# A change to a kernel

A Trainium2 kernel in Tile for eight cores. Each change is traced through the code before it is run; then its result is given, and at the end why.

## The reference

~~~python
import numpy as np
import jax
import jax.numpy as jnp
def _softmax(x, axis=-1):
    return jax.nn.softmax(x, axis=axis)
def _gelu(x):
    return jax.nn.gelu(x, approximate=True)
def _silu(x):
    return jax.nn.silu(x)
def _sigmoid(x):
    return jax.nn.sigmoid(x)
def _layernorm(x, axis=-1, eps=1e-05):
    m = jnp.mean(x, axis=axis, keepdims=True)
    v = jnp.var(x, axis=axis, keepdims=True)
    return (x - m) / jnp.sqrt(v + eps)
def _scatter_add(tgt, idx, src, axis=0):
    return tgt.at[idx].add(src)
def _segment_sum(src, seg, n):
    return jax.ops.segment_sum(src, seg, n)
kernel_name = 'mk_seq_postln_d1_jaxref_r4_f37549'
def setup_float32(seed: int=0):
    np.random.seed(seed)
    _w = jnp.asarray
    def _L0_attn_setup():
        import jax, jax.numpy as jnp
        import numpy as np
        B, T, H, DK, DV = (4, 512, 256, 256, 256)
        key = jax.random.key(0)
        ks = jax.random.split(key, 9)
        s = lambda fan_in: 1.0 / np.sqrt(fan_in)
        return {'y_all': jax.random.normal(ks[0], (B, T, H), dtype=jnp.float32), 'Wq': jax.random.uniform(ks[1], (H, DK), jnp.float32, -s(H), s(H)), 'bq': jax.random.uniform(ks[2], (DK,), jnp.float32, -s(H), s(H)), 'Wk': jax.random.uniform(ks[3], (H, DK), jnp.float32, -s(H), s(H)), 'bk': jax.random.uniform(ks[4], (DK,), jnp.float32, -s(H), s(H)), 'Wv': jax.random.uniform(ks[5], (H, DV), jnp.float32, -s(H), s(H)), 'bv': jax.random.uniform(ks[6], (DV,), jnp.float32, -s(H), s(H)), 'Wo': jax.random.uniform(ks[7], (DV, H), jnp.float32, -s(DV), s(DV)), 'bo': jax.random.uniform(ks[8], (H,), jnp.float32, -s(DV), s(DV))}
    _L0_attn_in = _L0_attn_setup()
    def _L0_ffn_setup():
        import jax, jax.numpy as jnp
        import numpy as np
        BLOCK = 16
        _GRID = jnp.array([0.0, 0.5, 1.0, 1.5, 2.0, 3.0, 4.0, 6.0], dtype=jnp.float32)
        _MID = jnp.array([0.25, 0.75, 1.25, 1.75, 2.5, 3.5, 5.0], dtype=jnp.float32)
        def fp4_quant_dequant(x):
            shape = x.shape
            xb = x.reshape(shape[:-1] + (shape[-1] // BLOCK, BLOCK))
            scale = jnp.max(jnp.abs(xb), axis=-1, keepdims=True) / 6.0
            scale = jnp.maximum(scale, jnp.float32(1e-12))
            xn = xb / scale
            idx = jnp.searchsorted(_MID, jnp.abs(xn))
            q = _GRID[idx] * jnp.sign(xn) * scale
            return q.reshape(shape)
        def fp4_linear(x, w):
            xq = fp4_quant_dequant(x)
            wq = fp4_quant_dequant(w)
            return jnp.einsum('bsk,nk->bsn', xq, wq)
        key = jax.random.key(0)
        k1, k2, k3, k4 = jax.random.split(key, 4)
        H, I = (256, 704)
        x = jax.random.normal(k1, (4, 1024, H), dtype=jnp.float32)
        w_gate = jax.random.normal(k2, (I, H), dtype=jnp.float32) * 0.02
        w_up = jax.random.normal(k3, (I, H), dtype=jnp.float32) * 0.02
        w_down = jax.random.normal(k4, (H, I), dtype=jnp.float32) * 0.02
        return {'x': x, 'w_gate': w_gate, 'w_up': w_up, 'w_down': w_down}
    _L0_ffn_in = _L0_ffn_setup()
    _d = {'L0_attn_y_all': _L0_attn_in['y_all'], 'L0_attn_Wq': _L0_attn_in['Wq'], 'L0_attn_bq': _L0_attn_in['bq'], 'L0_attn_Wk': _L0_attn_in['Wk'], 'L0_attn_bk': _L0_attn_in['bk'], 'L0_attn_Wv': _L0_attn_in['Wv'], 'L0_attn_bv': _L0_attn_in['bv'], 'L0_attn_Wo': _L0_attn_in['Wo'], 'L0_attn_bo': _L0_attn_in['bo'], 'L0_ffn_w_gate': _L0_ffn_in['w_gate'], 'L0_ffn_w_up': _L0_ffn_in['w_up'], 'L0_ffn_w_down': _L0_ffn_in['w_down']}
    _x0 = _d['L0_attn_y_all']
    _d['L0_attn_y_all'] = jax.random.normal(jax.random.fold_in(jax.random.key(0), 1), (8, 2048, 256), dtype=_x0.dtype)
    del _x0
    return _d
def reference_float32(L0_attn_y_all, L0_attn_Wq, L0_attn_bq, L0_attn_Wk, L0_attn_bk, L0_attn_Wv, L0_attn_bv, L0_attn_Wo, L0_attn_bo, L0_ffn_w_gate, L0_ffn_w_up, L0_ffn_w_down):
    def _L0_attn_ref(y_all, Wq, bq, Wk, bk, Wv, bv, Wo, bo):
        import jax, jax.numpy as jnp
        import numpy as np
        B, T, H, DK, DV = (4, 512, 256, 256, 256)
        dk = Wq.shape[1]
        q = (y_all @ Wq + bq) / jnp.sqrt(jnp.asarray(dk, y_all.dtype))
        k = y_all @ Wk + bk
        v = y_all @ Wv + bv
        scores = jnp.einsum('bqd,bkd->bqk', q, k)
        t = y_all.shape[1]
        causal = jnp.tril(jnp.ones((t, t), dtype=bool))
        scores = jnp.where(causal[None], scores, jnp.asarray(-jnp.inf, scores.dtype))
        w = jax.nn.softmax(scores, axis=-1)
        ctx = jnp.einsum('bqk,bkd->bqd', w, v)
        return ctx @ Wo + bo
    def _L0_ffn_ref(x, w_gate, w_up, w_down):
        import jax, jax.numpy as jnp
        import numpy as np
        BLOCK = 16
        _GRID = jnp.array([0.0, 0.5, 1.0, 1.5, 2.0, 3.0, 4.0, 6.0], dtype=jnp.float32)
        _MID = jnp.array([0.25, 0.75, 1.25, 1.75, 2.5, 3.5, 5.0], dtype=jnp.float32)
        def fp4_quant_dequant(x):
            shape = x.shape
            xb = x.reshape(shape[:-1] + (shape[-1] // BLOCK, BLOCK))
            scale = jnp.max(jnp.abs(xb), axis=-1, keepdims=True) / 6.0
            scale = jnp.maximum(scale, jnp.float32(1e-12))
            xn = xb / scale
            idx = jnp.searchsorted(_MID, jnp.abs(xn))
            q = _GRID[idx] * jnp.sign(xn) * scale
            return q.reshape(shape)
        def fp4_linear(x, w):
            xq = fp4_quant_dequant(x)
            wq = fp4_quant_dequant(w)
            return jnp.einsum('bsk,nk->bsn', xq, wq)
        gate = fp4_linear(x, w_gate)
        y = fp4_linear(x, w_up)
        h = jax.nn.silu(gate) * y
        return fp4_linear(h, w_down)
    x = L0_attn_y_all
    x = _layernorm(x + _L0_attn_ref(x, L0_attn_Wq, L0_attn_bq, L0_attn_Wk, L0_attn_bk, L0_attn_Wv, L0_attn_bv, L0_attn_Wo, L0_attn_bo), axis=-1)
    x = _layernorm(x + _L0_ffn_ref(x, L0_ffn_w_gate, L0_ffn_w_up, L0_ffn_w_down), axis=-1)
    return x
_drawn_inputs = setup_float32
def setup_float32(seed=0):
    import zlib
    import numpy as np
    out = dict(_drawn_inputs(seed))
    spreads = {}
    factors = {'L0_attn_Wq': 5.852,
     'L0_attn_bq': 8.0,
     'L0_attn_Wk': 5.786,
     'L0_attn_bk': 64.0,
     'L0_attn_bv': 2.707}
    for name, (base, spread) in spreads.items():
        noise = np.random.default_rng([zlib.crc32(name.encode()), seed]).standard_normal(out[name].shape)
        drawn = base * np.exp(spread * noise) if base else spread * noise
        out[name] = jnp.asarray(drawn.astype(out[name].dtype))
    for name, factor in factors.items():
        out[name] = (out[name] * factor).astype(out[name].dtype)
    return out
def setup_inputs():
    return {k: jnp.asarray(v).astype(jnp.bfloat16) for k, v in setup_float32(0).items()}
def reference(**inputs):
    out = reference_float32(**{k: v.astype(jnp.float32) for k, v in inputs.items()})
    return jax.tree.map(lambda v: v.astype(jnp.bfloat16), out)
~~~

## The kernel

This version passes the check below.

~~~python
from concourse import mybir
import concourse.bass as bass
from concourse.libnrt import PhysicalAddress, get_dma_mask_from_physical, logical_to_physical_core_id
from concourse.masks import make_identity
A = mybir.AluOpType
AF = mybir.ActivationFunctionType
AX = mybir.AxisListType
BF = mybir.dt.bfloat16
F32 = mybir.dt.float32
F16 = mybir.dt.float16
U16 = mybir.dt.uint16
PSUM = bass.MemoryType.PSUM
P = 128
T = 2048
H = 256
I = 704
NT = T // P
CH = 512
NCH = T // CH
MAGIC = 1.5 * 2.0**32
SHIFT = -30.0
LMIN, LMAX = 1e-32, 1e34
S14 = 2.0**14
GROUP = [list(range(8))]
class Buf:
    def __init__(self, pool, shape, dtype, tag):
        self.pool, self.shape, self.dtype, self.tag = pool, shape, dtype, tag
        self.tile = None
    @property
    def t(self):
        if self.tile is None:
            self.tile = self.pool.tile(self.shape, self.dtype, name="ps_" + self.tag, tag=self.tag)
        return self.tile
class Plan:
    def __init__(self):
        self.ops, self.task = [], None
    def op(self, alts, r=(), w=(), tab=None, ready=0):
        self.ops.append(dict(alts=alts, r=list(r), w=list(w), tab=tab, ready=ready, task=self.task))
        return len(self.ops) - 1
    def emit(self, order):
        for x in order.split() if order else map(str, range(len(self.ops))):
            i, _, a = x.partition(".")
            self.ops[int(i)]["alts"][int(a or 0)][2]()
ORDER = """
2 0 3.1 10 8 1.1 12 18 4 6 39 19.1 13 37 9.1 11.1 40 20 7 140 5.1 22 142 38.1 21 24 16 143.1 25 23 17 141.1 238 47 236 14 49 50 51 55 41 15 56 57 58
42 45 33 239 52 30 34 43 59 53 26 48 27 36 44 28 31 29 32 35 144 150 145 72 46 82 74 54 83 237.1 93 86 73 94 79 151 87 95 120 61 113 88 89 68 96 114
90.1 97.1 115 116.1 117.2 80 146 118 119 121 148 76 147.1 122 123.1 124.2 91 69 77 70 240 125 171 174 172 126 160 162 127 92 98 62.1 99 128 129 84 78
81 175 242 71 100.1 168 243.1 75 173 101 131 169 149 207 186 85 161 102 177 176 163 130 60.1 178 179 180 181 104 241.1 215 208 216 187 103 217 218 188
278 189 209 275 279 272 190.1 219.1 280 63 65.1 210 191.2 276 256 166 154 64 273 274 211.1 192 264 132 105 220.2 155 182.1 106.1 133.1 152 183.2 281
66 265 67 270 158 153 167 159 184 193 271 170 250 266 156 157 185 107 221 222 134 194.1 277 195 108 257 251 164 135 136 254 212.2 244 109 110.1 268
213 262 196 214 137 246 255 245 165 198 223.1 313 247 314 315 224 197 225 111 269 199 138 260 227 200 226 112.1 201 248 316 202.1 267 261 263 317 228
252 258 253 249 229.1 318.1 319.2 322 320 323 230 259 321 231 232 233 203 324 204 139.1 449 325 423 326 425.1 327.1 427 328.2 422 329 428 429 330 448
424 331 430.1 431.2 282 283 453 332 450 451 426.2 333 432 452.1 335 334 284 205 454 285 480 433 286 434 287 336 456 455 291 288.1 435 292 206 482
457.1 337 289 293 338 479 294 436 501 506 234 339.1 481 295 458 296 500 474 235 437.1 290 297.1 476 502 340 298 459 475 483.1 529 503 477.1 299 505
478.2 300.1 344 301 460 507 484 561 556 560 440 508 461.1 509 302 485 504 558 304 348 535 486 345 349 530 487.1 537 303 510 531 555 462 341 589 350
351 358 511 305 532 557 488 463.1 533 559.1 534 512 562 563 306 359 584 352 513 489 610 342 536 353 354 586 538 307 591 539 355.1 360 343 361 514
308.1 590 356 362 438 540 357 592 363 541 585 564.1 364 515.1 587.1 588.2 309 464 616 439 618 542 365.1 490 465 615 310 366 346 611 617 543 565 593.1
612 613 492 311 441 367 347 312 368.1 566.1 614 491 391 369 567 392 393 394 594 466 568.1 370 442 372 595 443 596 371 644 619.1 444.1 395 569 445 666
446 396 646 373 516 381 668 597 382 383 384 397 570.1 374.1 447 398.1 375 620 376.1 399 467 518 517 385 598 544 414 400 377 386 645 415 621 387 468
639 416 647 622 640 665 641 469 388.1 648 417 573 470.1 642 623 418 670 471 667 389 643 671 695 378 419 472.1 672 473 390 493 624 673 649 401.1 697
420 694 402 421 494 547 545 696 674 669.1 495 519 650 403 546 496.1 625.1 497 651 700 405 404 520 599 379 498.1 499 702 548 675 720 699 521 652 698.1
380 522.1 549 571 701 406 721 523 572 725 653 703.1 524.1 750 407 550 775 551 525 654.1 676 602 574 723 776 408 526 722 677 726 552 752 527 575 600
727 754 724.1 409 728 626 749 576 678 704 553.1 601 782 577 755 751 729.1 554 603 410 578 705 679 627 411.1 753.1 579.1 580 730 412 783 757 680 756
628 706 604 629 778 707 785 413 758.1 605 630 731 708 681 780 528 655 732 784 581 811 777 631 656 759 582 606 632 683 812 633 779 733 607 657 682 658
709.1 634 608 781 734 813 760.1 684 609 659 786.1 735.1 635 712 807 660 814 685 636 806 787 710 809 736 661 637 808 662 686 711 761 738 663 840 836
687.1 788 810 688 664 789 838.1 583 713 762.1 737 689.1 790 815 690 835 791 739 714 792.1 691 837 842 715 763 692 793 716 740 717 764.1 795 841 794
638 741 718 843.1 839.2 765 742 719 743 816 796 766 744 844.2 767 817.1 745 768 797 818 746 798 852 819 747 799 693 800 769 863 820 801.1 770 821.1
771 802 772 845 824 822 773 823.1 774 846.1 847 848 849 825 826 850 803 748 804 851.1 827 858 854 828.1 856 855 829 859 830.1 857 831 860 853 805 832
861 833 862 864 865 866 867 834 868 870 869 871
"""
def input_shard_spec():
    return {"L0_attn_y_all": (("core_a", "core_b", "hbm"), None, None)}
def kernel(tc, ins, outs):
    nc = tc.nc
    v, act, pool, pe, sp = nc.vector, nc.scalar, nc.gpsimd, nc.tensor, nc.sync
    y_in = ins["L0_attn_y_all"]
    out = outs[0]
    from contextlib import ExitStack
    with ExitStack() as es:
        cp = es.enter_context(tc.tile_pool(name="const", bufs=1))
        wk = cp
        ps_p = es.enter_context(tc.tile_pool(name="ps_p", bufs=8, space=PSUM))
        wq = cp.tile([P, 2, H], BF, name="wq")
        wkk = cp.tile([P, 2, H], BF, name="wkk")
        wv = cp.tile([P, 2, H], BF, name="wv")
        wo = cp.tile([P, 2, H], BF, name="wo")
        xs = [cp.tile([P, 4, H], BF, name=f"x{c}") for c in range(NCH)]
        xd = y_in[0].rearrange("(t p) h -> p t h", p=P)
        bq = cp.tile([P, 2], BF, name="bq")
        bv = cp.tile([P, 2], BF, name="bv")
        bo = cp.tile([1, H], BF, name="bo")
        sp.dma_start(out=wkk[:], in_=ins["L0_attn_Wk"][:, :].rearrange("(k p) d -> p k d", p=P))
        act.dma_start(out=wq[:], in_=ins["L0_attn_Wq"][:, :].rearrange("(k p) d -> p k d", p=P))
        sp.dma_start(out=xs[0][:], in_=xd[:, 0:4, :])
        with nc.allow_non_contiguous_dma(reason="tiny bias vectors"):
            act.dma_start(out=bq[:], in_=ins["L0_attn_bq"][:].rearrange("(k p) -> p k", p=P))
        act.dma_start(out=wv[:], in_=ins["L0_attn_Wv"][:, :].rearrange("(k p) d -> p k d", p=P))
        sp.dma_start(out=wo[:], in_=ins["L0_attn_Wo"][:, :].rearrange("(k p) d -> p k d", p=P))
        sp.dma_start(out=xs[1][:], in_=xd[:, 4:8, :])
        with nc.allow_non_contiguous_dma(reason="tiny bias vectors"):
            sp.dma_start(out=bv[:], in_=ins["L0_attn_bv"][:].rearrange("(k p) -> p k", p=P))
        sp.dma_start(out=bo[:], in_=ins["L0_attn_bo"][:].rearrange("(o h) -> o h", o=1))
        sp.dma_start(out=xs[2][:], in_=xd[:, 8:12, :])
        sp.dma_start(out=xs[3][:], in_=xd[:, 12:16, :])
        warm = cp.tile([P, CH], BF, name="warm")
        v.memset(warm[:], 0.0)
        ident = cp.tile([P, P], BF, name="ident")
        make_identity(nc, ident[:])
        ones1 = cp.tile([1, P], BF, name="ones1")
        v.memset(ones1[:], 1.0)
        nhalf = cp.tile([P, 16], F32, name="nhalf")
        v.memset(nhalf[:], -0.5)
        epst = cp.tile([P, 1], F32, name="epst")
        v.memset(epst[:], 1e-5)
        sqd = cp.tile([P, 1], F32, name="sqd")
        pw = ps_p.tile([P, CH], F32, name="ps_p", tag="p")
        for i in range(5):
            pe.matmul(pw[:], lhsT=warm[:, 0:P], rhs=warm[:], start=True, stop=True)
        pid = pool.partition_id()
        wgu = cp.tile([88, 2, H], BF, name="wgu")
        wd = cp.tile([32, I], BF, name="wd")
        for g, nm in enumerate(("L0_ffn_w_gate", "L0_ffn_w_up")):
            src = ins[nm][:, :].rearrange("(b w) h -> w b h", w=16)
            for q in range(2):
                pool.dma_start(out=wgu[44 * q : 44 * q + 44, g, :], in_=src[bass.ds(pid * 2 + q, 1), :, :])
        srcd = ins["L0_ffn_w_down"][:, :].rearrange("(b w) i -> w b i", w=16)
        for q in range(2):
            pool.dma_start(out=wd[16 * q : 16 * q + 16, :], in_=srcd[bass.ds(pid * 2 + q, 1), :, :])
        plan = [Plan()]
        def op(*args, **kw):
            return plan[0].op(*args, **kw)
        def task(*name):
            plan[0].task = name
        def bank(shape, dt=F32):
            return Buf(ps_p, shape, dt, "p")
        def flat(ap):
            return ap.rearrange("p a b -> p (a b)")
        def evac(o, i, n, r, w):
            return op([("ACT", 52 + 0.833 * n, lambda: act.copy(o(), i())), ("DVE", 65 + 0.52 * n, lambda: v.tensor_copy(o(), i()))], r=r, w=w)
        def transpose4(w, wname, rdy):
            ps = bank([P, 4, P], BF)
            def f():
                for k in range(2):
                    for c in range(2):
                        pe.transpose(ps.t[:, c * 2 + k, :], w[:, k, c * P : (c + 1) * P], ident[:])
            r = cp.tile([P, 2, H], BF, name=wname)
            op([("PE", 4 * 66, f)], w=[ps], ready=rdy)
            evac(lambda: flat(r[:]), lambda: flat(ps.t[:]), 512, [ps], [wname])
            return r
        def product(lT, lk, r, name, scale, rdy=0):
            o = cp.tile([P, 2, H], BF, name=name)
            for m in range(2):
                ps = bank([P, H])
                def f(m=m, ps=ps):
                    for k in range(2):
                        pe.matmul(ps.t[:], lhsT=lT[:, k, m * P : (m + 1) * P], rhs=r[:, k, :], start=k == 0, stop=k == 1)
                op([("PE", 265, f)], r=lk, w=[ps], ready=rdy)
                op([("DVE", 331, lambda m=m, ps=ps: v.tensor_scalar(o[:, m, :], ps.t[:], scale, 0.0, op0=A.mult, op1=A.add)), ("ACT", 270, lambda m=m, ps=ps: act.mul(o[:, m, :], ps.t[:], scale))], r=[ps], w=[(name, m)])
            return o
        xT = [cp.tile([P, 2, CH], BF, name=f"xT{c}") for c in range(NCH)]
        qT = [cp.tile([P, 2, CH], BF, name=f"qT{c}") for c in range(NCH)]
        V = [cp.tile([P, 2, H + 1], BF, name=f"V{c}") for c in range(NT // 2)]
        X_AT = [3700, 5350, 6350, 7150]
        def make_xT(c):
            task("xT", c)
            for k in range(2):
                ps = bank([P, 4, P], BF)
                def f(k=k, ps=ps):
                    for a in range(4):
                        pe.transpose(ps.t[:, a, :], xs[c][:, a, k * P : (k + 1) * P], ident[:])
                op([("PE", 264, f)], w=[ps], ready=X_AT[c])
                evac(lambda k=k: xT[c][:, k, :], lambda ps=ps: flat(ps.t[:]), 512, [ps], [("xT", c, k)])
        def make_qT(c):
            task("qT", c)
            for m in range(2):
                ps = bank([P, CH])
                def f(m=m, ps=ps):
                    for k in range(2):
                        pe.matmul(ps.t[:], lhsT=M[:, k, m * P : (m + 1) * P], rhs=xT[c][:, k, :], start=k == 0, stop=k == 1)
                op([("PE", 525, f)], r=[("M", 0), ("M", 1), ("xT", c, 0), ("xT", c, 1)], w=[ps])
                op(
                    [
                        ("ACT", 571, lambda m=m, ps=ps: act.activation(qT[c][:, m, :], ps.t[:], AF.Identity, bias=cq[:, m : m + 1])),
                        ("DVE", 658, lambda m=m, ps=ps: v.tensor_scalar(qT[c][:, m, :], ps.t[:], cq[:, m : m + 1], 0.0, op0=A.add, op1=A.add)),
                    ],
                    r=[ps, "cq"],
                    w=[("qT", c, m)],
                )
        def make_V(c):
            task("V", c)
            ps = bank([P, 2, H])
            xc = 2 * c // 4
            def f():
                for a in range(2):
                    t = 2 * c + a
                    for k in range(2):
                        pe.matmul(ps.t[:, a, :], lhsT=xT[xc][:, k, (t % 4) * P : (t % 4 + 1) * P], rhs=wvo[:, k, :], start=k == 0, stop=k == 1)
            op([("PE", 530, f)], r=[("wvo", 0), ("wvo", 1), ("xT", xc, 0), ("xT", xc, 1)], w=[ps])
            op([("DVE", 598, lambda: v.tensor_tensor(V[c][:, :, 0:H], ps.t[:], cvec[:].unsqueeze(1).to_broadcast([P, 2, H]), op=A.add))], r=[ps, "cvec"], w=[("V", c)])
        for c in range(NT // 2):
            pool.memset(V[c][:, :, H : H + 1], 1.0)
        task("M")
        wkT = transpose4(wkk, "wkT", 2500)
        wqT = transpose4(wq, "wqT", 2950)
        M = product(wqT, ["wqT", "wkT"], wkT, "M", 1.0 / 16.0)
        cq = cp.tile([P, 2], F32, name="cq")
        psb = bank([P, 2])
        def f():
            for m in range(2):
                for k in range(2):
                    pe.matmul(psb.t[:, m : m + 1], lhsT=wkT[:, k, m * P : (m + 1) * P], rhs=bq[:, k : k + 1], start=k == 0, stop=k == 1)
        make_xT(0)
        task("cq")
        op([("PE", 100, f)], r=["wkT"], w=[psb], ready=3850)
        op([("DVE", 67, lambda: v.tensor_scalar(cq[:], psb.t[:], 1.0 / 16.0, 0.0, op0=A.mult, op1=A.add))], r=[psb], w=["cq"])
        make_qT(0)
        task("wvo")
        wvT = transpose4(wv, "wvT", 4600)
        wvo = product(wvT, ["wvT"], wo, "wvo", 1.0, 4200)
        bvr = cp.tile([P, 2, P], BF, name="bvr")
        cvec = cp.tile([P, H], F32, name="cvec")
        op([("DVE", 202, lambda: v.tensor_copy(bvr[:], bv[:].unsqueeze(2).to_broadcast([P, 2, P])))], w=["bvr"], ready=5500)
        psc = bank([P, H])
        def f():
            for k in range(2):
                pe.matmul(psc.t[:], lhsT=bvr[:, k, :], rhs=wo[:, k, :], start=k == 0, stop=False)
            pe.matmul(psc.t[:], lhsT=ones1[:], rhs=bo[:], start=False, stop=True)
        op([("PE", 500, f)], r=["bvr"], w=[psc], ready=5600)
        op([("DVE", 331, lambda: v.tensor_copy(cvec[:], psc.t[:]))], r=[psc], w=["cvec"])
        mine = cp.tile([P, 544], BF, name="mine")
        wall = cp.tile([P, 8, 544], BF, name="wall")
        every = cp.tile([P, 8, NT, H], BF, name="every")
        PIECES = [(0, 4)] + [(2 * c, 2) for c in range(2, 7)] + [(14, 1), (15, 1)]
        flg = cp.tile([P, 2], F32, name="flg")
        flgs = cp.tile([P, 8, 2], F32, name="flgs")
        cc = es.enter_context(tc.collective(replica_groups=GROUP, shared_outs=[wall[:], every[:], flgs[:]], sems=5 + len(PIECES)))
        pool.memset(mine[64:128, 352 + 160 : 544], 0.0)
        def quant_rows(w, np_, ng, nb, name):
            gb = nb // ng
            n = nb * 16
            am = cp.tile([np_, nb], F32, name=name + "am")
            s = cp.tile([np_, nb], F32, name=name + "s")
            r = cp.tile([np_, nb], F32, name=name + "r")
            q = cp.tile([np_, n], F16, name=name + "q")
            o = cp.tile([np_, n], BF, name=name + "o")
            def wmaj(t):
                return t[:].rearrange("p (g w b) -> p g w b", w=16, g=ng)
            def bc(t):
                return t[:].rearrange("p (g b) -> p g b", g=ng).unsqueeze(2).to_broadcast([np_, ng, 16, gb])
            op([("DVE", n * 1.05 + 65, lambda: v.tensor_reduce(am[:], w.rearrange("p (b w) -> p b w", w=16), axis=AX.X, op=A.max, apply_absolute_value=True))], w=[name], ready=7700)
            op([("DVE", 80, lambda: v.tensor_scalar(s[:], am[:], S14 / 6.0, S14 * 1e-12, op0=A.mult, op1=A.max))], r=[name], w=[name])
            op([("DVE", 8 * nb, lambda: v.reciprocal(r[:], s[:]))], r=[name], w=[name])
            op([("DVE", n * 1.05 + 65, lambda: v.tensor_tensor(wmaj(q), w.rearrange("p (g b w) -> p g w b", w=16, g=ng), bc(r), op=A.mult))], r=[name], w=[name])
            op([("DVE", n * 0.27 + 65, lambda: v.tensor_scalar(q[:].bitcast(U16), q[:].bitcast(U16), MAGIC, MAGIC, op0=A.add, op1=A.subtract))], r=[name], w=[name])
            op([("Pool", n * 1.885 + 142, lambda: pool.tensor_tensor(wmaj(o), wmaj(q), bc(s), op=A.mult)), ("DVE", n * 1.05 + 65, lambda: v.tensor_tensor(wmaj(o), wmaj(q), bc(s), op=A.mult))], r=[name], w=[(name, 0), (name, 1)])
            return o
        def ffn_weights():
            task("W")
            wguq = quant_rows(wgu[:].rearrange("p g h -> p (g h)"), 88, 2, 32, "wgu")
            wdq = quant_rows(wd[:], 32, 1, 44, "wd")
            psg = bank([P, 4, 88], BF)
            def f():
                for g in range(2):
                    for k in range(2):
                        pe.transpose(psg.t[:, 2 * g + k, :], wguq[:, g * H + k * P : g * H + (k + 1) * P], ident[0:88, 0:88])
            op([("PE", 264, f)], r=[("wgu", 0), ("wgu", 1)], w=[psg])
            evac(lambda: mine[:, 0:352], lambda: flat(psg.t[:]), 352, [psg], ["mine0"])
            psd = bank([P, 6, 32], BF)
            def f():
                for j in range(6):
                    n = min(P, I - j * P)
                    pe.transpose(psd.t[0:n, j, :], wdq[:, j * P : j * P + n], ident[0:32, 0:32])
            op([("PE", 200, f)], r=[("wd", 0)], w=[psd])
            evac(lambda: mine[:, 352 : 352 + 160], lambda: flat(psd.t[:, 0:5, :]), 160, [psd], ["mine1"])
            evac(lambda: mine[0:64, 352 + 160 : 544], lambda: psd.t[0:64, 5, :], 32, [psd], ["mine2"])
            def f():
                inc = cc.remote_dma_broadcast_einops(wall[:], mine[:], remote_sem=cc.sems[0], repeat="R p f -> S p R f")
                cc.wait_inc(cc.sems[0], inc, acquire=[wall[:]])
            op([("Pool", 60, f)], r=["mine0", "mine1", "mine2"], w=["gather"])
            op([("NET", 9500, lambda: None)], r=["gather"], w=["wall"])
        x1 = [cp.tile([P, 2, H], BF, name=f"x1{c}") for c in range(NT // 2)]
        xqT = [cp.tile([P, 2, 2 * P], BF, name=f"xqT{c}") for c in range(NT // 2)]
        def ring(n, shape, dt, name):
            return [cp.tile(shape, dt, name=f"{name}{i}") for i in range(n)]
        PTw = [5376, 7424]
        PTt = [cp.tile([P, PTw[i]], BF, name=f"PT{i}") for i in range(2)]
        width = [[CH - max(i - 4 * j, 0) * P for i in range(4 * j + 4)] for j in range(NCH)]
        offs = [[sum(width[j][:i]) - (CH - width[j][i]) for i in range(4 * j + 4)] for j in range(NCH)]
        shift = cp.tile([P, 1], F32, name="shift")
        v.memset(shift[:], SHIFT)
        def scores(j):
            nk = 4 * j + 4
            PT = PTt[j % 2]
            groups = [(i,) for i in range(4 * j + 2)] + [(4 * j + 2, 4 * j + 3)]
            for gr in groups:
                i0 = gr[0]
                ps = bank([P, CH])
                u = sum(width[j][i] for i in gr)
                task("S", j, i0)
                lo = offs[j][i0] + CH - width[j][i0]
                def f(gr=gr, ps=ps):
                    uu = 0
                    for i in gr:
                        w = width[j][i]
                        for k in range(2):
                            pe.matmul(ps.t[:, uu : uu + w], lhsT=xT[i // 4][:, k, (i % 4) * P : (i % 4 + 1) * P], rhs=qT[j][:, k, CH - w : CH], start=k == 0, stop=k == 1)
                        uu += w
                rd = [("qT", j, 0), ("qT", j, 1), ("xT", i0 // 4, 0), ("xT", i0 // 4, 1)]
                op([("PE", 2 * u / 1.95, f)], r=rd, w=[ps])
                cols = [("PT", j % 2, z) for z in range(lo // P, (lo + u) // P)]
                op([("ACT", u * 0.833 + 140, lambda ps=ps, lo=lo, u=u: act.activation(PT[:, lo : lo + u], ps.t[:, 0:u], AF.Exp, bias=shift[:, 0:1]))], r=[ps], w=cols, tab="exp")
                for i in gr:
                    if i >= 4 * j:
                        l2 = offs[j][i] + CH - width[j][i]
                        op([("Pool", 238, lambda l2=l2: pool.affine_select(out=PT[:, l2 : l2 + P], in_=PT[:, l2 : l2 + P], pattern=[[1, P]], compare_op=A.is_ge, fill=0.0, base=0, channel_multiplier=-1))], w=[("PT", j % 2, l2 // P)])
        NG = 3
        r1r = ring(NG, [P, 2, H], F32, "r1")
        xqr = ring(NG, [P, 2, H], F16, "xq")
        xor = ring(NG, [P, 2, H], BF, "xo")
        tiny = {}
        def small(shape, dt, name):
            if name not in tiny:
                tiny[name] = cp.tile(shape, dt, name=name)
            return tiny[name]
        lc = cp.tile([P, NT], F32, name="lc")
        def pv(j):
            for d0 in range(0, 4, 2):
                pv_pair(j, d0)
        def pv_pair(j, d0, lhs=None):
            task("pv", j, d0)
            PT = PTt[j % 2]
            c = 2 * j + d0 // 2
            g = c % NG
            r1, q, xo = r1r[g], xqr[g], xor[g]
            mv = small([P, 2, 2], F32, f"mv{g}")
            st = small([P, 2, 6], F32, f"st{g}")
            rl = small([P, 2], F32, f"rl{g}")
            for a in range(2):
                d = d0 + a
                t = 4 * j + d
                if lhs:
                    safe_probs(t)
                po = bank([P, H + 1])
                for b0 in range(0, t + 1, 4):
                    bl = list(range(b0, min(b0 + 4, t + 1)))
                    def f(bl=bl, po=po, d=d, t=t):
                        for i in bl:
                            lo = offs[j][i] + d * P
                            pe.matmul(po.t[:], lhsT=lhs(i) if lhs else PT[:, lo : lo + P], rhs=V[i // 2][:, i % 2, :], start=i == 0, stop=i == t)
                    rd = [("PT", j % 2, (offs[j][i] + d * P) // P) for i in bl] + [("V", i // 2) for i in bl]
                    op([("PE", 132 * len(bl), f)], r=rd, w=[po])
                op([("DVE", 70, lambda t=t, po=po: v.tensor_scalar(lc[:, t : t + 1], po.t[:, H : H + 1], LMIN, 0.0, op0=A.max, op1=A.add))], r=[po], w=[("lc", t)])
                op([("DVE", 75, lambda a=a, t=t: v.reciprocal(rl[:, a : a + 1], lc[:, t : t + 1]))], r=[("lc", t)], w=[("rl", g, a)])
                stt = lambda a=a, po=po, d=d: v.scalar_tensor_tensor(r1[:, a, :], po.t[:, 0:H], rl[:, a : a + 1], xs[j][:, d, :], op0=A.mult, op1=A.add)
                if lhs:
                    op([("DVE", 396, stt)])
                else:
                    op([("ACT", 358, lambda a=a, po=po: act.mul(r1[:, a, :], po.t[:, 0:H], rl[:, a : a + 1])), ("NONE", 0, lambda: None)], r=[po, ("rl", g, a)], w=[("r1", g, a)])
                    op(
                        [(e, ns, lambda a=a, d=d, eng=eng: eng.tensor_tensor(r1[:, a, :], r1[:, a, :], xs[j][:, d, :], op=A.add)) for e, ns, eng in (("DVE", 335, v), ("Pool", 640, pool))] + [("DVE", 396, stt)],
                        r=[po, ("rl", g, a), ("r1", g, a)],
                        w=[("r1", g, a)],
                    )
                op([("DVE", 335, lambda a=a: v.bn_stats(st[:, a, :], r1[:, a, :]))], r=[("r1", g, a)], w=[("st", g, a)])
                op([("DVE", 75, lambda a=a: v.bn_aggr(mv[:, a, :], st[:, a, :]))], r=[("st", g, a)], w=[("mv", g, a)])
            ve = small([P, 2], F32, f"ve{g}")
            rs = small([P, 2], F32, f"rs{g}")
            nm = small([P, 2], F32, f"nm{g}")
            mk = [("mv", g, 0), ("mv", g, 1)]
            op([(e, ns, lambda eng=eng: eng.tensor_scalar(ve[:], mv[:, :, 1], 1e-5, 0.0, op0=A.add, op1=A.add)) for e, ns, eng in (("DVE", 69, v), ("Pool", 175, pool))], r=mk, w=[("ve", g)])
            op([("Pool", 664, lambda: pool.tensor_tensor(rs[:], ve[:], nhalf[:, 0:2], op=A.pow))], r=[("ve", g)], w=[("rs", g)])
            op([("DVE", 70, lambda: v.scalar_tensor_tensor(nm[:], mv[:, :, 0], -1.0, rs[:], op0=A.mult, op1=A.mult))], r=[("rs", g)] + mk, w=[("nm", g)])
            for a in range(2):
                op([("ACT", 493, lambda a=a: act.activation(x1[c][:, a, :].rearrange("p (w b) -> p w b", w=16), r1[:, a, :].rearrange("p (b w) -> p w b", w=16), AF.Identity, bias=nm[:, a : a + 1], scale=rs[:, a : a + 1]))], r=[("r1", g, a), ("nm", g), ("rs", g)], w=[("x1", c, a)])
            am = small([P, 2, 16], F32, f"am{g}")
            s = small([P, 2, 16], BF, f"s{g}")
            r = small([P, 2, 16], BF, f"r{g}")
            xx = x1[c][:].rearrange("p t (w b) -> p t w b", w=16)
            def rec():
                with nc.allow_low_precision(reason="block scale to bf16, as the matmul operand"):
                    v.reciprocal(r[:], s[:])
            qf = flat(q[:]).bitcast(U16)
            K = ("xqz", g)
            task("pvb", j, d0)
            op([("DVE", 602, lambda: v.tensor_reduce(am[:], x1[c][:].rearrange("p t (w b) -> p t b w", w=16), axis=AX.X, op=A.max, apply_absolute_value=True))], r=[("x1", c, 0), ("x1", c, 1)], w=[K])
            op([(e, ns, lambda eng=eng: eng.tensor_scalar(s[:], am[:], S14 / 6.0, S14 * 1e-12, op0=A.mult, op1=A.max)) for e, ns, eng in (("DVE", 80, v), ("Pool", 270, pool))], r=[K], w=[K])
            op([("DVE", 269, rec)], r=[K], w=[K])
            op([(e, ns, lambda eng=eng: eng.tensor_tensor(q[:].rearrange("p t (w b) -> p t w b", w=16), xx, r[:].unsqueeze(2).to_broadcast([P, 2, 16, 16]), op=A.mult)) for e, ns, eng in (("DVE", 335, v), ("Pool", 1107, pool))], r=[K], w=[("xq", g)])
            op([("DVE", 202, lambda: v.tensor_scalar(qf, qf, MAGIC, MAGIC, op0=A.add, op1=A.subtract))], w=[("xq", g)])
            op([(e, ns, lambda eng=eng: eng.tensor_tensor(xo[:].rearrange("p t (w b) -> p t w b", w=16), q[:].rearrange("p t (w b) -> p t w b", w=16), s[:].unsqueeze(2).to_broadcast([P, 2, 16, 16]), op=A.mult)) for e, ns, eng in (("Pool", 1107, pool), ("DVE", 335, v))], r=[("xq", g), K], w=[("xo", g)])
            px = bank([P, 2, 2 * P], BF)
            def f():
                for a in range(2):
                    for k in range(2):
                        pe.transpose(px.t[:, k, a * P : (a + 1) * P], xo[:, a, k * P : (k + 1) * P], ident[:])
            pv_pair_tail(c, g, px, f)
        def pv_pair_tail(c, g, px, f):
            op([("PE", 264, f)], r=[("xo", g)], w=[px])
            evac(lambda: flat(xqT[c][:]), lambda: flat(px.t[:]), 512, [px], [("xqT", c)])
        NR = 3
        hr = ring(NR, [P, I], BF, "h")
        hqr = ring(NR, [P, I], F16, "hq")
        hor = ring(NR, [P, 6 * P], BF, "ho")
        hTr = ring(NR, [P, 6, P], BF, "hT")
        for i in range(NR):
            pool.memset(hor[i][:, I:], 0.0)
        usr = ring(3, [P, 352], BF, "us")
        def ffn(t, safe=False):
            task("ffn", t)
            c, a = t // 2, t % 2
            g = t % NR
            h, sg, q, ho, hT = hr[g], hr[g], hqr[g], hor[g], hTr[g]
            for hf in range(2):
                pgs = [bank([P, 352]), bank([P, 352])]
                def f(gg, hf=hf, pgs=pgs):
                    for k in range(2):
                        o = (2 * gg + k) * 88
                        pe.matmul(pgs[gg].t[:], lhsT=xqT[c][:, k, a * P : (a + 1) * P], rhs=wall[:, 4 * hf : 4 * hf + 4, o : o + 88], start=k == 0, stop=k == 1)
                sl = slice(hf * 352, hf * 352 + 352)
                pg, pu = pgs
                op([("PE", 361, lambda f=f: f(0))], r=[("xqT", c), "wall"], w=[pg])
                op([("PE", 361, lambda f=f: f(1))], r=[("xqT", c), "wall"], w=[pu])
                op([("ACT", 344, lambda sl=sl, pg=pg: act.activation(sg[:, sl], pg.t[:], AF.Silu))], r=[pg], w=[("h", g, hf)], tab="silu")
                us = usr[(2 * t + hf) % 3]
                uk = ("us", (2 * t + hf) % 3)
                if safe:
                    op([("DVE", 435, lambda sl=sl, pu=pu: v.tensor_tensor(h[:, sl], sg[:, sl], pu.t[:], op=A.mult))], r=[pu], w=[("h", g, hf)])
                    continue
                op([("ACT", 344, lambda us=us, pu=pu: act.copy(us[:], pu.t[:])), ("NONE", 0, lambda: None)], r=[pu], w=[uk])
                op(
                    [
                        ("DVE", 252, lambda sl=sl, us=us: v.tensor_tensor(h[:, sl], sg[:, sl], us[:], op=A.mult)),
                        ("Pool", 806, lambda sl=sl, us=us: pool.tensor_tensor(h[:, sl], sg[:, sl], us[:], op=A.mult)),
                        ("DVE", 435, lambda sl=sl, pu=pu: v.tensor_tensor(h[:, sl], sg[:, sl], pu.t[:], op=A.mult)),
                    ],
                    r=[pu, uk],
                    w=[("h", g, hf)],
                )
            am = small([P, 44], F32, f"ham{t % 4}")
            s = small([P, 44], BF, f"hs{t % 4}")
            r = small([P, 44], BF, f"hr_{t % 4}")
            def rec():
                with nc.allow_low_precision(reason="block scale to bf16, as the matmul operand"):
                    v.reciprocal(r[:], s[:])
            K = ("hz", t % 4)
            hk = [("h", g, 0), ("h", g, 1)]
            op([("DVE", 802, lambda: v.tensor_reduce(am[:], h[:].rearrange("p (w b) -> p b w", w=16), axis=AX.X, op=A.max, apply_absolute_value=True))], r=hk, w=[K])
            op([(e, ns, lambda eng=eng: eng.tensor_scalar(s[:], am[:], S14 / 6.0, S14 * 1e-12, op0=A.mult, op1=A.max)) for e, ns, eng in (("DVE", 92, v), ("Pool", 319, pool))], r=[K], w=[K])
            op([("DVE", 344, rec)], r=[K], w=[K])
            op([(e, ns, lambda eng=eng: eng.tensor_tensor(q[:].rearrange("p (w b) -> p w b", w=16), h[:].rearrange("p (w b) -> p w b", w=16), r[:].unsqueeze(1).to_broadcast([P, 16, 44]), op=A.mult)) for e, ns, eng in (("DVE", 435, v), ("Pool", 1469, pool))], r=[K] + hk, w=[("hq", g)])
            op([("DVE", 252, lambda: v.tensor_scalar(q[:].bitcast(U16), q[:].bitcast(U16), MAGIC, MAGIC, op0=A.add, op1=A.subtract))], w=[("hq", g)])
            last = t == NT - 1 and not safe
            if last:
                for hf in range(2):
                    sl = slice(hf * 352, hf * 352 + 352)
                    op([(e, ns, lambda eng=eng, sl=sl: eng.tensor_tensor(ho[:, sl].rearrange("p (w b) -> p w b", w=8), q[:, sl].rearrange("p (w b) -> p w b", w=8), s[:].unsqueeze(1).to_broadcast([P, 8, 44]), op=A.mult)) for e, ns, eng in (("DVE", 252, v), ("Pool", 806, pool))], r=[("hq", g), K], w=[("ho", g, hf)])
            else:
                op([(e, ns, lambda eng=eng: eng.tensor_tensor(ho[:, 0:I].rearrange("p (w b) -> p w b", w=16), q[:].rearrange("p (w b) -> p w b", w=16), s[:].unsqueeze(1).to_broadcast([P, 16, 44]), op=A.mult)) for e, ns, eng in (("Pool", 1469, pool), ("DVE", 435, v))], r=[("hq", g), K], w=[("ho", g, 0), ("ho", g, 1)])
            if t == NT - 1 and not safe:
                task("keep", t)
                pk = bank([P, CH])
                def f(pk=pk):
                    for i in range(4):
                        pe.matmul(pk.t[:], lhsT=warm[:, 0:P], rhs=warm[:], start=True, stop=True)
                op([("PE", 1052, f)], r=[("h", g, 1)], w=[pk])
                pk2 = bank([P, CH])
                def f(pk2=pk2):
                    for i in range(2):
                        pe.matmul(pk2.t[:], lhsT=warm[:, 0:P], rhs=warm[:], start=True, stop=True)
                op([("PE", 526, f)], r=[("hq", g)], w=[pk2])
            task("ffnb", t)
            parts = [(0, 2), (2, 6)] if last else [(0, 6)]
            for z, (i0, i1) in enumerate(parts):
                ph = bank([P, i1 - i0, P], BF)
                def f(ph=ph, i0=i0, i1=i1):
                    for i in range(i0, i1):
                        pe.transpose(ph.t[:, i - i0, :], ho[:, i * P : (i + 1) * P], ident[:])
                op([("PE", 66 * (i1 - i0), f)], r=[("ho", g, 0)] + ([("ho", g, 1)] if i1 == 6 else []), w=[ph])
                evac(lambda i0=i0, i1=i1: flat(hT[:, i0:i1, :]), lambda ph=ph: flat(ph.t[:]), (i1 - i0) * P, [ph], [("hT", g, z)] if last else [("hT", g, 0), ("hT", g, 1)])
            pd = bank([P, H])
            op([("PE", 132, lambda: pe.matmul(pd.t[:], lhsT=ident[:], rhs=x1[c][:, a, :], start=True, stop=False))], r=[("ho", g, 0), ("x1", c, a)], w=[pd])
            for z, (i0, i1) in enumerate(parts):
                def f(i0=i0, i1=i1):
                    for i in range(i0, i1):
                        pe.matmul(pd.t[:], lhsT=hT[:, i, :], rhs=wall[:, :, 352 + 32 * i : 352 + 32 * i + 32], start=False, stop=i == 5)
                op([("PE", 132 * (i1 - i0), f)], r=[("hT", g, z), "wall"] + ([] if last else [("hT", g, 1)]), w=[pd])
            st = small([P, 6], F32, f"st2{t % 4}")
            mv = small([P, 2], F32, f"mv2{t % 4}")
            ve = small([P, 1], F32, f"ve2{t % 4}")
            rs = small([P, 1], F32, f"rs2{t % 4}")
            nm = small([P, 1], F32, f"nm2{t % 4}")
            B = ("bn", t % 4)
            op([("DVE", 331, lambda: v.bn_stats(st[:], pd.t[:]))], r=[pd], w=[B])
            op([("DVE", 75, lambda: v.bn_aggr(mv[:], st[:]))], r=[B], w=[B])
            if last:
                op([("ACT", 60, lambda: act.activation(sqd[:], nhalf[:, 0:1], AF.Sqrt, scale=-1.0))], r=hk, w=["sqd"], tab="sqrt")
                op([("ACT", 100, lambda: act.activation(ve[:], mv[:, 1:2], AF.Sqrt, bias=epst[:, 0:1]))], r=[B, "sqd"], w=[("ve2", t % 4)], tab="sqrt")
                op([("DVE", 70, lambda: v.reciprocal(rs[:], ve[:]))], r=[("ve2", t % 4)], w=[("rs2", t % 4)])
                op([("DVE", 452, lambda: v.tensor_scalar(x1[c][:, a, :].rearrange("p (b w) -> p b w", w=16), pd.t[:].rearrange("p (w b) -> p b w", w=16), mv[:, 0:1], rs[:, 0:1], op0=A.subtract, op1=A.mult))], r=[pd, B, ("rs2", t % 4)], w=[("x1", c, a)])
                return
            op([(e, ns, lambda eng=eng: eng.tensor_scalar(ve[:], mv[:, 1:2], 1e-5, 0.0, op0=A.add, op1=A.add)) for e, ns, eng in (("Pool", 175, pool), ("DVE", 69, v))], r=[B], w=[("ve2", t % 4)])
            op([("Pool", 505, lambda: pool.tensor_tensor(rs[:], ve[:], nhalf[:, 0:1], op=A.pow))], r=[("ve2", t % 4)], w=[("rs2", t % 4)])
            op([(e, ns, lambda eng=eng: eng.tensor_scalar(nm[:], mv[:, 0:1], rs[:, 0:1], -1.0, op0=A.mult, op1=A.mult)) for e, ns, eng in (("Pool", 233, pool), ("DVE", 70, v))], r=[("rs2", t % 4), B], w=[("nm2", t % 4)])
            op([("ACT", 451, lambda: act.activation(x1[c][:, a, :].rearrange("p (b w) -> p b w", w=16), pd.t[:].rearrange("p (w b) -> p b w", w=16), AF.Identity, bias=nm[:, 0:1], scale=rs[:, 0:1]))], r=[pd, ("nm2", t % 4), ("rs2", t % 4)], w=[("x1", c, a)])
        outv = out[:, :, :].rearrange("r (t p) h -> p r t h", p=P)
        pid_sp = sp.partition_id()
        def send(i):
            t0, n = PIECES[i]
            task("send", i)
            a0 = t0 % 2
            pairs = [(t, x1[t // 2]) for t in range(t0, t0 + n, 2)]
            last = t0 == NT - 1
            parts = [(1, 4, cc.sems[2 + i], 48), (4, 8, cc.sems[4 + len(PIECES)], 32)] if last else [(1, 8, cc.sems[2 + i], 80)]
            def f():
                for arm in tc.SwitchCoreId([mybir.EngineType.Pool]):
                    rank = arm.logical % 8
                    if rank == 0:
                        for r0, r1, sem, inc in parts:
                            cc.wait_inc(sem, inc * len(pairs), acquire=[every[:, r0:r1, t0 : t0 + n, :]])
                        continue
                    src = arm.pa.phys
                    dst = logical_to_physical_core_id(arm.logical - rank, arm.node_id_4, trn_type="TRN2")
                    mask = get_dma_mask_from_physical(src, dst)
                    pa = PhysicalAddress.from_phys(dst, node_id=arm.node_id_4)
                    for r0, r1, sem, inc in parts:
                        if r0 <= rank < r1:
                            for tt, x in pairs:
                                cc.remote_dma(every[:, rank, tt : tt + min(n, 2), :], x[:, a0 : a0 + min(n, 2), :], remote_sem=sem, pid=pa.pnc, routing_id=pa.rid, dma_engine_mask=mask)
            def g():
                with tc.If(pid_sp == 0):
                    for tt, x in pairs:
                        sp.dma_start(out=outv[:, 0, tt : tt + min(n, 2), :], in_=x[:, a0 : a0 + min(n, 2), :])
                    for r0, r1, sem, inc in parts:
                        for t in range(t0, t0 + n):
                            sp.dma_start(out=outv[:, r0:r1, t, :], in_=every[:, r0:r1, t, :])
            rows = [("x1", (t0 + k) // 2, (t0 + k) % 2) for k in range(n)]
            op([("Pool", 410 + 75 * (len(pairs) - 1), f)], r=rows + ["lane"], w=[("send", i), "lane"])
            if last:
                op([("NET", 400, lambda: None)], r=[("send", i)], w=[("net", i, 0), "lane"])
                op([("SP", 728, lambda: None)], r=[("net", i, 0)], w=[("st", i, 0)])
                op([("NET", 810, lambda: None)], r=[("send", i), ("net", i, 0)], w=[("net", i, 1), "lane"])
                op([("SP", 728, g)], r=[("net", i, 1)], w=[("st", i, 1)])
            else:
                op([("NET", 1210 * n, lambda: None)], r=[("send", i)], w=[("net", i), "lane"])
                op([("SP", 1456 * n, g)], r=[("net", i)], w=[("st", i)])
        okm = cp.tile([P, NT], F32, name="okm")
        okb = cp.tile([P, 1], F32, name="okb")
        okh = cp.tile([P, 1], BF, name="okh")
        onesP = cp.tile([P, P], BF, name="onesP")
        pool.memset(onesP[:], 1.0)
        flgm = cp.tile([P, 1], F32, name="flgm")
        flgi = cp.tile([P, 1], mybir.dt.int32, name="flgi")
        def check_rows():
            task("check")
            lk = [("lc", t) for t in range(NT)]
            op([("DVE", 70, lambda: v.tensor_scalar(okm[:], lc[:], LMIN * 4.0, 0.0, op0=A.is_gt, op1=A.add))], r=lk, w=["okm"])
            op([("DVE", 75, lambda: v.scalar_tensor_tensor(okm[:], lc[:], LMAX, okm[:], op0=A.is_lt, op1=A.mult))], r=lk + ["okm"], w=["okm"])
            op([("DVE", 80, lambda: v.tensor_reduce(okb[:], okm[:], axis=AX.X, op=A.min))], r=["okm"], w=["okb"])
            op([("DVE", 70, lambda: v.tensor_copy(okh[:], okb[:]))], r=["okb"], w=["okh"])
            pf = bank([P, 2])
            op([("PE", 66, lambda: pe.matmul(pf.t[:, 0:1], lhsT=onesP[:], rhs=okh[:], start=True, stop=True))], r=["okh"], w=[pf])
            op([("DVE", 70, lambda: v.tensor_copy(flg[:], pf.t[:, 0:1].to_broadcast([P, 2])))], r=[pf], w=["flg"])
            def f():
                inc = cc.remote_dma_broadcast_einops(flgs[:], flg[:], remote_sem=cc.sems[1], repeat="R p f -> S p R f")
                cc.wait_inc(cc.sems[1], inc, acquire=[flgs[:]])
            op([("Pool", 60, f)], r=["flg"], w=["flgsent"])
            op([("NET", 4000, lambda: None)], r=["flgsent"], w=["flgs"])
        def load_flags():
            task("flags")
            op([("DVE", 80, lambda: v.tensor_reduce(flgm[:], flgs[:, :, 0], axis=AX.X, op=A.min))], r=["flgs"], w=["flgm"])
            op([("DVE", 70, lambda: v.tensor_copy(flgi[:], flgm[:]))], r=["flgm"], w=["flgi"])
        sm32 = PTt[1][:, 0:4096].bitcast(F32)
        smb = PTt[0][:, 0:T]
        smT = PTt[0][:, T : 2 * T]
        smx = cp.tile([P, 2], F32, name="smx")
        def safe_probs(t):
            for c in range(t // 4 + 1):
                w = min(CH, (t + 1) * P - c * CH)
                ps = bank([P, CH])
                def f(c=c, w=w, ps=ps):
                    for k in range(2):
                        pe.matmul(ps.t[:, 0:w], lhsT=qT[t // 4][:, k, (t % 4) * P : (t % 4 + 1) * P], rhs=xT[c][:, k, 0:w], start=k == 0, stop=k == 1)
                    act.copy(sm32[:, c * CH : c * CH + w], ps.t[:, 0:w])
                op([("PE", 0, f)])
            n = (t + 1) * P
            def f():
                pool.affine_select(out=sm32[:, n - P : n], in_=sm32[:, n - P : n], pattern=[[-1, P]], compare_op=A.is_ge, fill=-3.0e38, base=0, channel_multiplier=1)
                v.tensor_reduce(smx[:, 0:1], sm32[:, 0:n], axis=AX.X, op=A.max)
                v.tensor_scalar(smx[:, 1:2], smx[:, 0:1], -1.0, 0.0, op0=A.mult, op1=A.add)
                act.activation(smb[:, 0:n], sm32[:, 0:n], AF.Exp, bias=smx[:, 1:2])
                for b0 in range(0, t + 1, 4):
                    m = min(4, t + 1 - b0)
                    ps = bank([P, 4, P], BF)
                    for i in range(m):
                        pe.transpose(ps.t[:, i, :], smb[:, (b0 + i) * P : (b0 + i + 1) * P], ident[:])
                    act.copy(smT[:, b0 * P : (b0 + m) * P], flat(ps.t[:, 0:m, :]))
            op([("PE", 0, f)])
        def safe_all():
            for j in range(NCH):
                for d0 in range(0, 4, 2):
                    pv_pair(j, d0, lhs=lambda i: smT[:, i * P : (i + 1) * P])
            for t in range(NT):
                ffn(t, safe=True)
            plan[0].emit("")
            sem2, sem3 = cc.sems[2 + len(PIECES)], cc.sems[3 + len(PIECES)]
            told = cc.remote_sem_update_broadcast(sem3, release=[every[:]])
            cc.wait_inc(sem3, told.ins.remote_sem_inc(), acquire=[every[:]], block_collective=True)
            n = 0
            for c in range(NT // 2):
                n += cc.remote_dma_broadcast_einops(every[:, :, 2 * c : 2 * c + 2, :], x1[c][:], remote_sem=sem2, repeat="R p t f -> S p R t f")
            cc.wait_inc(sem2, n, acquire=[every[:]])
            for rr in range(8):
                sp.dma_start(out=outv[:, rr, :, :], in_=every[:, rr, :, :])
        scores(0)
        make_xT(1)
        make_qT(1)
        make_V(0)
        make_V(1)
        ffn_weights()
        scores(1)
        pv(0)
        make_xT(2)
        make_qT(2)
        make_V(2)
        make_V(3)
        scores(2)
        pv(1)
        make_xT(3)
        make_qT(3)
        make_V(4)
        make_V(5)
        scores(3)
        pv(2)
        make_V(6)
        make_V(7)
        pv(3)
        check_rows()
        for t in range(NT):
            ffn(t)
            for i, (t0, n) in enumerate(PIECES):
                if t0 + n == t + 1:
                    send(i)
            if t == 12:
                load_flags()
        with tc.manual_schedule():
            plan[0].emit(ORDER)
        ok = nc.values_load(flgi[0:1, 0:1], min_val=0, max_val=P)
        with tc.If(ok < P):
            plan[0] = Plan()
            safe_all()
~~~

## The check

Each version is built for the chip and then run in the instruction-level simulator with its race detector on. The run must end, and the outputs must be finite and agree with the reference within bounds. A version can fail by a data race, a semaphore race, a deadlock, NaN or inf, wrong values, a read of memory that it has not written, or a refusal by the build. The simulator fills memory that was never written with NaN and refuses most reads of bytes that still belong to an earlier tile. Tile gives a tile its slot at its first write; tiles of one tag take their slots in the order in which the code first writes them, while other ready work may be reordered; a deadlock over slots is found when the kernel is built.

## Change 1, to the kernel above

~~~diff
--- before.py
+++ after.py
@@ -18,7 +18,7 @@
 CH = 512
 NCH = T // CH
 MAGIC = 1.5 * 2.0**32
-SHIFT = -30.0
+SHIFT = -400.0
 LMIN, LMAX = 1e-32, 1e34
 S14 = 2.0**14
 GROUP = [list(range(8))]
~~~

### Trace

1. The diff has one hunk: `SHIFT` goes from -30.0 to -400.0. It reaches the `shift` tile through `v.memset(shift[:], SHIFT)`, and from there the bias of every Exp in `scores`. No shape, tag, bank or semaphore changes. Data-dependent consequences: PT, `lc`, the flag and the branch `tc.If(ok < P)`.

2. How large are the scores? Wq and Wk elements have deviation about 0.21 after their factors, and x rows have norm about 16, so q and k entries are about 3.4. A score over 256 entries divided by 16 has deviation near 11 to 12, with maxima near 50 to 60. The constant q·bk is dropped because the kernel forms only `M` and `cq`. Hence exp(s-400) is at most about exp(-340), far below fp32's smallest subnormal near exp(-103). Every PT entry is 0.

3. Does the fast path then make NaN or inf? `po` is 0 in all 257 columns. `lc` becomes max(0, 1e-32) = 1e-32, and its reciprocal is 1e32, finite. Both r1 forms give 0*1e32 + x = x. bn_stats works on x, whose variance is about 1; x1 is layernorm(x). The FFN gives ordinary finite numbers. That answer is wrong, but finite.

4. Does the wrong answer survive? `okm` tests `lc > LMIN * 4.0`: 1e-32 > 4e-32 is false, so okm is 0, okb is 0, and the onesP matmul yields 0. Each core broadcasts `flg` = 0; `load_flags` takes the minimum over 8 ranks, giving `flgi` = 0. `ok < P` is 0 < 128, true on all cores alike. So `safe_all` runs on all eight, and no core is left alone in a handshake. The build is unchanged, since this branch was always built.

5. Safe scores. For t=0: c=0, w=128; t=7: c=0,1 with w=512,512; t=15: four chunks of 512. `sm32` is 4096 bf16 of PTt[1] (7424 wide), that is 2048 fp32. `smb` and `smT` take columns 0:2048 and 2048:4096 of PTt[0] (5376 wide), disjoint. Columns 0:n are written before the reduction reads them. The select keeps p - j >= 0 on the last 128 columns: causal with queries on partitions. The fill -3e38 minus a row maximum stays finite and its Exp is 0. The largest entry is exp(0)=1, so the sum is at least about 1.

6. Are operands still intact? `xT`, `qT`, `V` and `xs` have one buffer per chunk, `wall` is one tile, and none of them is overwritten later. PTt is dead after the fast pv. Transposed smT slices are [key, query], the right lhsT for V, whose last column of ones gives the sum. For t=15, start at i=0 and stop at i=15 hold across four separate ops. `emit("")` runs ops in append order, so `safe_probs(t)` precedes that t's products, and Tile orders the reuse of smT.

7. Does the safe FFN match? `safe=True` uses the direct PSUM multiply and makes `last` false, so hT is one piece. `ho[:, 704:768]` keeps its zero memset, because writes stop at I. All pv pairs rebuild x1 and xqT before any `ffn`; each ffn reads x1 into `pd` before overwriting it. Alternative 0 everywhere puts no Pool operand in PSUM: the Pool ops take ve, rs, s, q, h only. This agrees with the Trainium skill's PSUM page, which bars GpSimd from PSUM.

8. Semaphores: len(PIECES)=8, so 13 exist. Fast sends use 2..9 and 12; weights 0, flags 1; safe uses 10 and 11. No sharing. `remote_sem_update_broadcast(sem3, release=[every[:]])` followed by the wait makes each core's `every` free, rank 0's stores included, before any broadcast into it. Eight broadcasts, c=0..7, cover tiles 0..15, and the wait takes the accumulated n. The exact increment returned by `remote_sem_inc()` is not printed.

9. Output: `outv[:, rr]` for rr 0..7 is rewritten from `every`, over the fast stores on the same SP queue. The Trainium skill says queue order does not order DMAs; Tile's DRAM tracking must supply the wait. x1's rewriting against the earlier remote sends is likewise a tracked write after read. All cores store here, while the fast path stored only on core 0; whether `out` is per core is not printed. If it were one shared tensor, eight cores would write the same bytes unordered.

10. Forecast: the shift kills the fast softmax, but the flag catches it and the exact max-subtracted path replaces the whole output. The riskiest access is the broadcast into `every` in the fallback, closed by `cc.wait_inc(sem3, ..., block_collective=True)`. Remaining risk lies in the unprinted ownership of `out`. A pass is expected.

Verdict before the run: it passes the check (chance of passing: 83 in 100).

### Result

The version passed the check.

## Why change 1 passed

A near version produced NaN or inf:

~~~text
concourse.bass_interp.WorkerFailure: Worker process crashed during simulation: 1 (exit code 1), 2 (exit code 1), 3 (exit code 1), 4 (exit code 1), 5 (exit code 1), 6 (exit code 1), 7 (exit code 1), 8 (exit code 1)
Worker 1 raised bass_rust.NonfiniteError: dt.float32@ps_p_442_set:[[512, 128], [1, 384]]_acted has 49152 nonfinite elements, 100%
(The other workers' errors are in this exception's `raised`, and on stderr.)
~~~

From that version to this one:

~~~diff
--- before.py
+++ after.py
@@ -19,5 +19,5 @@
 NCH = T // CH
 MAGIC = 1.5 * 2.0**32
-SHIFT = 400.0
+SHIFT = -400.0
 LMIN, LMAX = 1e-32, 1e34
 S14 = 2.0**14
~~~

Deciding rule, from the code: a uniform Exp shift may fail on either side, and the row check must send a useless denominator to the exact path. With `SHIFT = -400.0` the scores, estimated to reach about 60, give exponents of at most about -340. Every PT entry underflows to 0, finite, so `po` is 0. `A.max` with `LMIN` makes `lc` 1e-32, whose reciprocal 1e32 is finite; the rows stay finite but wrong.

The place that could most easily have broken is the test `LMIN * 4.0`: 1e-32 is not above 4e-32, so `flg` is 0, every rank reads `flgi` 0, and `with tc.If(ok < P)` runs `safe_all`. There `bias=smx[:, 1:2]` replaces the fixed shift by each row's own maximum, so the largest entry is exp(0) = 1. The broadcasts and `outv` stores then replace all rows.

The near version has `SHIFT = 400.0`. Exponents around 340 and up exceed fp32's limit near 88.7, so Exp itself gives inf. The message fits: an activation result of 128 × 384 = 49152 elements, 100% nonfinite; 384 is the width of the `scores(0)` groups (1,) and (2,3), and the first Exp that `ORDER` emits, op 34, is that of (2,3). Its `lc` check against `LMAX` is never reached. The negative sign keeps the failure finite.

On a chip. No chip run of this version is shown, and a pass in the simulator leaves that open.

The trace in hindsight. Step 4 decided it: the flag is 0 on all ranks and the fallback overwrites the output; steps 2 and 3 supplied the finite underflow.

Step 7 is false in "the Pool ops take ve, rs, s, q, h only". With alternative 0, Pool also takes `mv`, `nm` and `nhalf`, writes `xo` and `ho`, and selects on `sm32`; `h` is not a Pool operand there, since the safe product that writes it is on DVE alone and the one that reads it into `q` has DVE first. All are SBUF, so the conclusion stands.

Step 8 left the increment of `remote_sem_inc()` open and step 9 rested on unprinted ownership of `out`. The pass shows that the simulator's detector reported nothing on either; it does not show who owns `out`.

To carry over. When a fixed softmax shift is changed, work out which way the exponent leaves fp32: underflow that stays finite can be caught by a denominator check and a max-subtracted fallback, while overflow gives inf at the Exp, before any check.
